# A change to a kernel

A Trainium2 kernel in raw Bass. Each change is traced through the code before it is run; then its result is given, and at the end why.

## The reference

~~~python
import numpy as np
import jax
import jax.numpy as jnp
def _softmax(x, axis=-1):
    return jax.nn.softmax(x, axis=axis)
def _gelu(x):
    return jax.nn.gelu(x, approximate=True)
def _silu(x):
    return jax.nn.silu(x)
def _sigmoid(x):
    return jax.nn.sigmoid(x)
def _layernorm(x, axis=-1, eps=1e-05):
    m = jnp.mean(x, axis=axis, keepdims=True)
    v = jnp.var(x, axis=axis, keepdims=True)
    return (x - m) / jnp.sqrt(v + eps)
def _scatter_add(tgt, idx, src, axis=0):
    return tgt.at[idx].add(src)
def _segment_sum(src, seg, n):
    return jax.ops.segment_sum(src, seg, n)
kernel_name = 'mk_prb_d1_jaxref_r8_fafdae'
def setup_inputs(seed: int=0):
    np.random.seed(seed)
    _w = jnp.asarray
    def _L0_attn_setup():
        import jax, jax.numpy as jnp
        import numpy as np
        import math
        FEATURE_DIM = 16
        NUM_HEADS = 16
        HIDDEN = 128
        HEAD_DIM = HIDDEN // NUM_HEADS
        EPS = 1e-12
        IU, JU = np.triu_indices(FEATURE_DIM, 1)
        RD = math.sqrt(FEATURE_DIM)
        RRD = math.sqrt(RD)
        R2 = math.sqrt(2.0)
        def taylor_feature_map(x):
            x2 = x[..., :, None] * x[..., None, :]
            off = x2[..., IU, JU]
            diag = jnp.square(x)
            ones = jnp.ones_like(x[..., :1])
            return jnp.concatenate([ones, x / RRD, diag / (RD * R2), off / RD], axis=-1)
        key = jax.random.key(seed)
        k0, k1, k2, k3, k4 = jax.random.split(key, 5)
        b, t = (2, 64)
        s = 1.0 / math.sqrt(HIDDEN)
        return {'hidden_states': jax.random.normal(k0, (b, t, HIDDEN), jnp.float32), 'Wq': jax.random.normal(k1, (NUM_HEADS * FEATURE_DIM, HIDDEN), jnp.float32) * s, 'Wk': jax.random.normal(k2, (NUM_HEADS * FEATURE_DIM, HIDDEN), jnp.float32) * s, 'Wv': jax.random.normal(k3, (HIDDEN, HIDDEN), jnp.float32) * s, 'Wo': jax.random.normal(k4, (HIDDEN, HIDDEN), jnp.float32) * s}
    _L0_attn_in = _L0_attn_setup()
    def _L0_ffn_setup():
        import jax, jax.numpy as jnp
        import numpy as np
        B, F, D, H, E, K = (4, 256, 128, 256, 8, 2)
        key = jax.random.key(seed)
        ks = jax.random.split(key, 9)
        sc = lambda k, shape, fan_in: jax.random.normal(k, shape, jnp.float32) * fan_in ** (-0.5)
        return {'x': jax.random.normal(ks[0], (B, F, D), jnp.float32), 'rw1': sc(ks[1], (D, D), D), 'rb1': jnp.zeros((D,), jnp.float32), 'rw2': sc(ks[2], (D, E), D), 'rb2': jnp.zeros((E,), jnp.float32), 'ew1': sc(ks[3], (E, D, H), D), 'eb1': jnp.zeros((E, H), jnp.float32), 'ew2': sc(ks[4], (E, H, D), H), 'eb2': jnp.zeros((E, D), jnp.float32)}
    _L0_ffn_in = _L0_ffn_setup()
    _d = {'L0_attn_hidden_states': _L0_attn_in['hidden_states'], 'L0_attn_Wq': _L0_attn_in['Wq'], 'L0_attn_Wk': _L0_attn_in['Wk'], 'L0_attn_Wv': _L0_attn_in['Wv'], 'L0_attn_Wo': _L0_attn_in['Wo'], 'L0_ffn_rw1': _L0_ffn_in['rw1'], 'L0_ffn_rb1': _L0_ffn_in['rb1'], 'L0_ffn_rw2': _L0_ffn_in['rw2'], 'L0_ffn_rb2': _L0_ffn_in['rb2'], 'L0_ffn_ew1': _L0_ffn_in['ew1'], 'L0_ffn_eb1': _L0_ffn_in['eb1'], 'L0_ffn_ew2': _L0_ffn_in['ew2'], 'L0_ffn_eb2': _L0_ffn_in['eb2']}
    _x0 = _d['L0_attn_hidden_states']
    _d['L0_attn_hidden_states'] = jax.random.normal(jax.random.fold_in(jax.random.key(seed), 1), (8, 256, 128), dtype=_x0.dtype)
    del _x0
    return _d
def reference(L0_attn_hidden_states, L0_attn_Wq, L0_attn_Wk, L0_attn_Wv, L0_attn_Wo, L0_ffn_rw1, L0_ffn_rb1, L0_ffn_rw2, L0_ffn_rb2, L0_ffn_ew1, L0_ffn_eb1, L0_ffn_ew2, L0_ffn_eb2):
    def _L0_attn_ref(hidden_states, Wq, Wk, Wv, Wo):
        import jax, jax.numpy as jnp
        import numpy as np
        import math
        FEATURE_DIM = 16
        NUM_HEADS = 16
        HIDDEN = 128
        HEAD_DIM = HIDDEN // NUM_HEADS
        EPS = 1e-12
        IU, JU = np.triu_indices(FEATURE_DIM, 1)
        RD = math.sqrt(FEATURE_DIM)
        RRD = math.sqrt(RD)
        R2 = math.sqrt(2.0)
        def taylor_feature_map(x):
            x2 = x[..., :, None] * x[..., None, :]
            off = x2[..., IU, JU]
            diag = jnp.square(x)
            ones = jnp.ones_like(x[..., :1])
            return jnp.concatenate([ones, x / RRD, diag / (RD * R2), off / RD], axis=-1)
        b, t, _ = hidden_states.shape
        q = (hidden_states @ Wq.T).reshape(b, t, NUM_HEADS, FEATURE_DIM).transpose(0, 2, 1, 3)
        k = (hidden_states @ Wk.T).reshape(b, t, NUM_HEADS, FEATURE_DIM).transpose(0, 2, 1, 3)
        v = (hidden_states @ Wv.T).reshape(b, t, NUM_HEADS, HEAD_DIM).transpose(0, 2, 1, 3)
        q = taylor_feature_map(q)
        k = taylor_feature_map(k)
        kv = jnp.cumsum(k[..., None, :] * v[..., :, None], axis=2)
        y = jnp.einsum('bhtD,bhtdD->bhtd', q, kv)
        z = jnp.cumsum(k, axis=2)
        denom = jnp.sum(q * z, axis=-1, keepdims=True) + EPS
        y = y / denom
        y = y.transpose(0, 2, 1, 3).reshape(b, t, NUM_HEADS * HEAD_DIM)
        return y @ Wo.T
    def _L0_ffn_ref(x, rw1, rb1, rw2, rb2, ew1, eb1, ew2, eb2):
        import jax, jax.numpy as jnp
        import numpy as np
        B, F, D, H, E, K = (4, 256, 128, 256, 8, 2)
        b, f, d = x.shape
        t = x.reshape(b * f, d)
        logits = jax.nn.silu(t @ rw1 + rb1) @ rw2 + rb2
        vals, idx = jax.lax.top_k(logits, K)
        rows = jnp.arange(t.shape[0])[:, None]
        masked = jnp.full_like(logits, -jnp.inf).at[rows, idx].set(vals)
        w = jax.nn.softmax(masked, axis=1)
        eh = jax.nn.silu(jnp.einsum('td,edh->teh', t, ew1) + eb1[None])
        eo = jnp.einsum('teh,ehd->ted', eh, ew2) + eb2[None]
        y = t + jnp.einsum('te,ted->td', w, eo)
        return y.reshape(b, f, d)
    x = L0_attn_hidden_states
    xn = _layernorm(x, axis=-1)
    x = x + _L0_attn_ref(xn, L0_attn_Wq, L0_attn_Wk, L0_attn_Wv, L0_attn_Wo) + _L0_ffn_ref(xn, L0_ffn_rw1, L0_ffn_rb1, L0_ffn_rw2, L0_ffn_rb2, L0_ffn_ew1, L0_ffn_eb1, L0_ffn_ew2, L0_ffn_eb2)
    return x
_drawn_inputs = setup_inputs
def setup_inputs(seed=0):
    import zlib
    import numpy as np
    out = dict(_drawn_inputs(seed))
    spreads = {'L0_ffn_rb1': (0.0, 0.1),
     'L0_ffn_rb2': (0.0, 0.1),
     'L0_ffn_eb1': (0.0, 0.377),
     'L0_ffn_eb2': (0.0, 0.1)}
    factors = {}
    for name, (base, spread) in spreads.items():
        noise = np.random.default_rng([zlib.crc32(name.encode()), seed]).standard_normal(out[name].shape)
        drawn = base * np.exp(spread * noise) if base else spread * noise
        out[name] = jnp.asarray(drawn.astype(out[name].dtype))
    for name, factor in factors.items():
        out[name] = (out[name] * factor).astype(out[name].dtype)
    return out
~~~

## The kernel

This version passes the check below. Parts that the changes do not touch are left out, as marked.

~~~python
import itertools
from contextlib import ExitStack
import concourse.bass as bass
from concourse import mybir
F32 = mybir.dt.float32
F32R = mybir.dt.float32r
BF16 = mybir.dt.bfloat16
I32 = mybir.dt.int32
U32 = mybir.dt.uint32
ALU = mybir.AluOpType
ACT = mybir.ActivationFunctionType
P = 128
RD = 4.0
EPS_LN = 1e-5
EPS_DEN = 1e-12
def fused_layer(nc, x, wqT, wkT, wvT, woT, rw1, rb1, rw2, rb2, ew1, eb1, ew2, eb2, out):
    B, TB, D = x.shape
    NT = TB // P
    TILES = B * NT
    FD = 16
    H = wqT.shape[1] // FD
    HD = D // H
    HD1 = HD + 1
    E, _, HID = ew1.shape
    NC = HID // P
    PAIRS = H // 2
    NG = H * FD // P
    Q_RUNS = ((0, 1, 2), (0, 1), (0,))
    K_RUNS = ((0,), (0,), (0, 1), (1, 2))
    KS = FD * 6
    STACK_DMAS = len(Q_RUNS) + len(K_RUNS)
    SW = TB + P
    VG = 32
    VROWS = NT * 4
    assert D == P and NT == 2 and PAIRS == E and NC == 2 and NG == 2
    x_v = x.rearrange("b (t p) d -> p (b t) d", p=P)
    out_v = out.rearrange("b (t p) d -> p (b t) d", p=P)
    parts_d = nc.dram_tensor("parts_scratch", (2, NG, 2, 3, P, TB), BF16, kind="Internal").ap()
    gate_d = nc.dram_tensor("gate_scratch", (2, E, TB), F32, kind="Internal").ap()
    with ExitStack() as ctx:
        def sb(name, shape, dt=F32):
            return ctx.enter_context(nc.sbuf_tensor(name, shape, dt))
        def bank(name, shape):
            return ctx.enter_context(nc.psum_tensor(name, shape, F32))
        def sem(name):
            return ctx.enter_context(nc.semaphore(name))
        ident = sb("ident", [P, P])
        warm = sb("warm", [P, 1])
        iota8 = sb("iota8", [P, E])
        den_row = sb("den_row", [P, 8, VG])
        wq_f = sb("wq_f", [P, H * FD])
        wk_f = sb("wk_f", [P, H * FD])
        wv_f = sb("wv_f", [P, D])
        wo_f = sb("wo_f", [P, D])
        rw1_f = sb("rw1_f", [P, D])
        rw2_f = sb("rw2_f", [P, E])
        rb1_c = sb("rb1_c", [P, 1])
# ... lines 58 to 63 left out
        wqk_lo = sb("wqk_lo", [P, 2, H * FD], F32R)
        wv_hi = sb("wv_hi", [P, 8, VG], F32R)
        wv_lo = sb("wv_lo", [P, 8, VG], F32R)
        rw1_hi = sb("rw1_hi", [P, D], F32R)
        rw1_lo = sb("rw1_lo", [P, D], F32R)
# ... lines 69 to 76 left out
        rstd0 = sb("rstd0", [P, TILES])
        minus_half = sb("minus_half", [P, TILES])
        newton = sb("newton", [P, TILES])
        rstd = sb("rstd", [P, TILES])
        xn = sb("xn", [P, 2, NT, D])
        xT_hi = sb("xT_hi", [P, 2, TB], F32R)
        xT_lo = sb("xT_lo", [P, 2, TB], F32R)
        q_stack = sb("q_stack", [KS, 2, H, TB], BF16)
        k_stack = sb("k_stack", [KS, 2, H, TB], BF16)
        v_pad = sb("v_pad", [P, 2, NT, 8, VG])
        v_b = sb("v_b", [P, 2, NT, 8, VG])
        r1T = sb("r1T", [P, 2, TB])
        gate = sb("gate", [P, 2, NT, E])
        oT = sb("oT", [P, 2, TB])
        gate_b = sb("gate_b", [P, 2, E, TB])
        parts = sb("parts", [P, NG, 2, 3, TB], BF16)
        rest = sb("rest", [P, NG, 2, TB])
        gateT = sb("gateT", [E, TB])
        w_att = sb("w_att", [P, PAIRS, 2, SW])
        yn = sb("yn", [P, 2, TB])
        y = sb("y", [P, NT, D])
        yT = sb("yT", [P, TB])
# ... lines 99 to 116 left out
        ps_y = bank("ps_y", [P, 2, TB])
        ps_t = bank("ps_t", [P, 512])
        ps_q = bank("ps_q", [P, 2, TB])
# ... lines 120 to 126 left out
        const_step = sem("const_step")
# ... lines 128 to 154 left out
        q_psum = sem("q_psum")
        part_h_done = sem("part_h_done")
        rest_done = sem("rest_done")
        part_m_done = sem("part_m_done")
        parts_ready = sem("parts_ready")
        parts_stored = [sem(f"parts_stored{g}") for g in range(NG)]
        stack_in = [sem(f"stack_in{g}") for g in range(NG)]
        s_psum = sem("s_psum")
        square_done = sem("square_done")
        one_added = sem("one_added")
        mask_done = sem("mask_done")
        pv_done = sem("pv_done")
        h_psum = sem("h_psum")
        silu_done = sem("silu_done")
        h_hi_done = sem("h_hi_done")
        h_lo_done = sem("h_lo_done")
        o_psum = sem("o_psum")
        o_weighed = sem("o_weighed")
        o_added = sem("o_added")
        yn_ready = sem("yn_ready")
        num_psum = sem("num_psum")
        den_step = sem("den_step")
# ... lines 177 to 182 left out
        ROUTE_STEPS = 9
        HALF = PAIRS // 2
        STATS_LATER = 3 * TILES // 4
        SMALL_DMAS = 3
        proj = [(wqk_hi[:, 0, :], wqk_lo[:, 0, :], wq_f[:, :]), (wqk_hi[:, 1, :], wqk_lo[:, 1, :], wk_f[:, :]),
                (rw1_hi[:, :], rw1_lo[:, :], rw1_f[:, :])]
        wv_pairs = wv_f[:, :].rearrange("p (g i d) -> p g i d", i=2, d=HD)
        proj += [(wv_hi[:, :, i * HD1:i * HD1 + HD], wv_lo[:, :, i * HD1:i * HD1 + HD], wv_pairs[:, :, i, :])
                 for i in range(2)]
        def for_batches(eng, batch):
            batch(0, 0, False, True)
            with eng.Fori(0, B // 2 - 1) as i:
                batch(i * 2 + 1, 1, True, True)
                batch(i * 2 + 2, 0, True, True)
            batch(B - 1, 1, True, False)
        def wait_used(eng, what, n):
            if not isinstance(n, int) or n > 0:
                eng.wait_ge(what, n)
        def qk_psum(b, g):
            return ps_y[:, :, :] if isinstance(b, int) and b == 0 and g == 1 else ps_q[:, :, :]
        block = ctx.enter_context(nc.Block())
        @block.sync
        def _(sp):
            sp.dma_start(x_all[:, 0:NT, :], x_v[:, 0:NT, :]).then_inc(first_x_in, 16)
            for n, (dst, src) in enumerate(((wq_f, wqT), (wk_f, wkT), (rw1_f, rw1), (wv_f, wvT))):
                sp.dma_start(dst[:, :], src).then_inc(proj_in[n], 16)
            for dst, src in ((rb1_c, rb1), (rw2_f, rw2), (rb2_b, rb2.to_broadcast([P, E]))):
                sp.dma_start(dst[:, :], src).then_inc(small_in, 16)
            sp.dma_start(x_all[:, NT:TILES, :], x_v[:, NT:TILES, :]).then_inc(other_x_in, 16)
            sp.dma_start(ew1_f[:, :, :], ew1.rearrange("e d h -> d e h")).then_inc(ew1_in, 16)
            for dst, src in ((eb1_c, eb1), (eb2_c, eb2), (wo_f, woT)):
                sp.dma_start(dst[:, :], src).then_inc(late_in, 16)
            def load_ew2(half):
                experts = slice(half * E // 2, (half + 1) * E // 2)
                sp.dma_start(ew2_f[:, NC * experts.start:NC * experts.stop, :],
                             ew2[experts, :, :].rearrange("e (c p) d -> p (e c) d", p=P)).then_inc(ew2_in[half], 16)
            def store_parts(b, r):
                for g in range(NG):
# ... lines 221 to 254 left out
            def store(b):
                sp.wait_ge(sum_added, b + 2)
                sp.nop(nofuse=True)
                sp.dma_start(out_v[:, bass.ds(b * NT, NT), :], x_all[:, bass.ds(b * NT, NT), :]).then_inc(out_stored, 16)
            store_parts(0, 0)
# ... lines 260 to 262 left out
            spread_gate(0, 0, 0)
            def batch(b, r, has_last, has_next):
                if has_next:
                    store_parts(b + 1, 1 - r)
                    load_stacks(b + 1, 1 - r, b * PAIRS)
                    spread_gate(b + 1, 1 - r, b * E)
                if has_last:
                    store(b - 1)
            for_batches(sp, batch)
            store(B - 1)
            sp.wait_ge(out_stored, 16 * B)
        @block.gpsimd
        def _(pool):
            pool.memset(minus_half[:, :], -0.5).then_inc(const_step, 1)
            pool.memset(ident[:, :], 0.0).then_inc(const_step, 1)
            pool.memset(den_row[:, :, :], 0.0).then_inc(const_step, 1)
            pool.wait_ge(const_step, 3)
            pool.affine_select(out=ident[:, :], in_=ident[:, :], compare_op=ALU.not_equal, fill=1.0,
                               base=0, pattern=[[-1, P]], channel_multiplier=1).then_inc(const_step, 1)
            pool.memset(den_row[:, :, HD:2 * HD1:HD1], 1.0).then_inc(const_step, 1)
            for w in (wv_hi, wv_lo):
                pool.memset(w[:, :, :].bitcast(F32), 0.0).then_inc(const_step, 1)
            pool.memset(v_b[:, :, :, :, :], 0.0).then_inc(const_step, 1)
            pool.iota(iota8[:, :], pattern=[[1, E]], base=0, channel_multiplier=0,
                      allow_small_or_imprecise_dtypes=True).then_inc(const_step, 1)
            def residual(b, r):
                pool.wait_ge(xn_ready, NT * (b + 1))
                pool.nop(nofuse=True)
                pool.tensor_tensor(x_all[:, bass.ds(b * NT, NT), :], x_all[:, bass.ds(b * NT, NT), :],
                                   xn[:, r, :, :], ALU.add).then_inc(residual_ready, 1)
            def part_l(b, g):
                pool.wait_ge(part_m_done, b * NG + (g + 1))
                pool.tensor_tensor(parts[:, g, :, 2, :], rest[:, g, :, :], parts[:, g, :, 1, :],
                                   ALU.subtract).then_inc(parts_ready, 1)
            def power(t0, t1, n):
                pool.wait_ge(var_done, n)
                pool.tensor_tensor(rstd0[:, t0:t1], var_eps[:, t0:t1], minus_half[:, t0:t1],
                                   ALU.pow).then_inc(pow_done, 1)
            def low_weights(e):
                pool.wait_ge(ew2_hi_done, e + 1)
                pool.tensor_tensor(ew2_lo[:, NC * e:NC * (e + 1), :], ew2_f[:, NC * e:NC * (e + 1), :],
                                   ew2_hi[:, NC * e:NC * (e + 1), :].bitcast(F32),
                                   ALU.subtract).then_inc(ew2_lo_done, 1)
            def mask(b, k):
                pool.wait_ge(one_added, b * PAIRS + (k + 1))
                pool.nop(nofuse=True)
                for j in range(2):
                    diag = w_att[:, k, j, :].rearrange("p (n q) -> p n q", q=P)[:, 0:3:2, :]
                    last = pool.affine_select(out=diag, in_=diag, compare_op=ALU.is_ge, fill=0.0, base=0,
                                              pattern=[[0, 2], [1, P]], channel_multiplier=-1)
                last.then_inc(mask_done, 1)
            def add_expert(b, r, e):
                pool.wait_ge(o_weighed, b * E + (e + 1))
                if e > 1:
                    pool.wait_ge(o_added, b * (E - 1) + (e - 1))
                pool.tensor_tensor(oT[:, r, :], oT[:, r, :], weighed[:, e % 2, :], ALU.add).then_inc(o_added, 1)
            power(0, NT, 1)
            for n, (hi, lo, w) in enumerate(proj):
                pool.wait_ge(w_hi_done, n + 1)
                pool.tensor_tensor(lo, w, hi.bitcast(F32), ALU.subtract).then_inc(w_lo_done, 1)
            power(NT, 2 * NT, 2)
            for e in range(E // 2):
                low_weights(e)
            power(2 * NT, STATS_LATER, 3)
            def batch(b, r, has_last, has_next):
                for k in range(PAIRS):
                    if has_next and k == 3:
                        part_l(b + 1, 1)
                    if not has_last and k == 6:
                        power(STATS_LATER, TILES, 3 + 2)
                    if not has_last and k < E // 2:
                        low_weights(E // 2 + k)
                    mask(b, k)
                    if k >= 3:
                        add_expert(b, r, k - 2)
                    elif has_last and k < 2:
                        add_expert(b - 1, 1 - r, E - 2 + k)
                    if has_next and k == 2:
                        part_l(b + 1, 0)
                    if k == 5:
                        residual(b, r)
            for_batches(pool, batch)
            add_expert(B - 1, 1, E - 2)
            add_expert(B - 1, 1, E - 1)
        @block.scalar
        def _(act):
            def split_proj(n):
                if n < len(proj_in):
                    act.wait_ge(proj_in[n], 16)
                if n == 3:
                    act.wait_ge(const_step, 7)
                act.activation(proj[n][0], proj[n][2], ACT.Copy).then_inc(w_hi_done, 1)
            def split_ew1(e):
                act.activation(ew1_hi[:, e, :], ew1_f[:, e, :], ACT.Copy).then_inc(ew1_hi_done, 1)
            def split_ew2(e):
                act.activation(ew2_hi[:, NC * e:NC * (e + 1), :], ew2_f[:, NC * e:NC * (e + 1), :],
                               ACT.Copy).then_inc(ew2_hi_done, 1)
            def xT(b, r):
                act.wait_ge(xT_psum, b + 1)
                act.activation(xT_hi[:, r, :], ps_t[:, 0:TB], ACT.Copy).then_inc(xT_hi_done, 1)
            def part_h(b, g):
                act.wait_ge(q_psum, b * NG + (g + 1))
                wait_used(act, parts_stored[g], b * 16)
                act.activation(parts[:, g, :, 0, :], qk_psum(b, g), ACT.Copy).then_inc(part_h_done, 1)
            def part_m(b, g):
                act.wait_ge(rest_done, b * NG + (g + 1))
                act.activation(parts[:, g, :, 1, :], rest[:, g, :, :], ACT.Copy).then_inc(part_m_done, 1)
            def r1(b, r):
                act.wait_ge(r1_psum, b + 1)
                act.activation(r1T[:, r, :], ps_t[:, 0:TB], ACT.Silu, bias=rb1_c[:, 0:1]).then_inc(r1_ready, 1)
            def tanh(b):
                act.wait_ge(route_step, b * ROUTE_STEPS + 7)
                act.activation(th[:, :], gap[:, :], ACT.Tanh, scale=0.5).then_inc(tanh_done, 1)
            def gate_T(b):
                act.wait_ge(gateT_psum, b + 1)
                wait_used(act, gate_stored, b * 16)
                act.activation(gateT[:, :], ps_t[0:E, 0:TB], ACT.Copy).then_inc(gateT_ready, 1)
            act.wait_ge(const_step, 1)
            act.activation(warm[:, :], minus_half[:, 0:1], ACT.Silu)
            split_proj(0)
            split_proj(1)
            xT(0, 0)
            split_proj(2)
            split_proj(3)
            split_proj(4)
            part_h(0, 0)
            part_m(0, 0)
            part_h(0, 1)
# ... lines 391 to 393 left out
            act.wait_ge(ew1_in, 16)
            split_ew1(0)
            split_ew1(1)
            tanh(0)
            for e in range(2, E):
                split_ew1(e)
            act.wait_ge(ew2_in[0], 16)
            for e in range(E // 2):
# ... lines 402 to 404 left out
            def square(b, k):
                act.wait_ge(s_psum, b * PAIRS + (k + 1))
                if k % HALF == 0:
                    wait_used(act, pv_done, b * 2 - 1 + k // HALF)
                act.activation(w_att[:, k, :, :], ps_s[:, :, 0:SW], ACT.Square, bias=1.0,
                               scale=1.0 / RD).then_inc(square_done, 1)
            def silu(b, e):
                act.wait_ge(h_psum, b * E + (e + 1))
                wait_used(act, h_lo_done, b * E + max(e - 1, 0))
                for c in range(NC):
                    last = act.activation(h_f[:, e % 2, c, :], ps_h[:, e % 2, c * TB:(c + 1) * TB], ACT.Silu,
                                          bias=eb1_c[:, e * NC + c:e * NC + c + 1])
                last.then_inc(silu_done, 1)
            def leave(b):
                act.wait_ge(pv_done, b * 2 + 2)
                wait_used(act, num_psum, b)
                act.activation(yn[:, :, :], ps_y[:, :, :], ACT.Copy).then_inc(yn_ready, 1)
            def y_T(b):
                act.wait_ge(yT_psum, b + 1)
                wait_used(act, out_psum, b)
                act.activation(yT[:, :], ps_q[:, 0, :], ACT.Copy).then_inc(yT_ready, 1)
            def batch(b, r, has_last, has_next):
                for k in range(PAIRS):
                    if has_next and k in (2, 3):
                        part_m(b + 1, k - 2)
                    square(b, k)
                    silu(b, k)
                    if not has_last and k < E // 2:
                        if k == 0:
                            act.wait_ge(ew2_in[1], 16)
                        split_ew2(E // 2 + k)
                    if has_next:
                        if k == 0:
                            xT(b + 1, 1 - r)
                        if k in (1, 2):
                            part_h(b + 1, k - 1)
                        if k == 1:
                            r1(b + 1, 1 - r)
                        if k == 3:
                            tanh(b + 1)
                        if k == 5:
                            gate_T(b + 1)
                    if has_last:
                        if k == 1:
                            leave(b - 1)
                        if k == 5:
                            y_T(b - 1)
# ... lines 452 to 455 left out
        def _(dve):
            ln_steps = itertools.count(1)
            def ordered(instruction):
                instruction.then_inc(ln_step, 1)
                dve.wait_ge(ln_step, next(ln_steps))
            def variance(t0, t1):
                for t in range(t0, t1):
                    last = dve.bn_stats(stats[:, t, :], x_all[:, t, :])
                ordered(last)
                for t in range(t0, t1):
                    last = dve.bn_aggr(mv[:, t, :], stats[:, t, :])
                ordered(last)
                dve.tensor_scalar(var_eps[:, t0:t1], mv[:, t0:t1, 1], EPS_LN, None, ALU.add).then_inc(var_done, 1)
            def deviation(t0, t1, n):
                dve.wait_ge(pow_done, n)
                s, v, c = rstd0[:, t0:t1], var_eps[:, t0:t1], newton[:, t0:t1]
                ordered(dve.tensor_tensor(c, s, s, ALU.mult))
                ordered(dve.tensor_tensor(c, c, v, ALU.mult))
                ordered(dve.tensor_scalar(c, c, -0.5, 1.5, ALU.mult, ALU.add))
                ordered(dve.tensor_tensor(rstd[:, t0:t1], s, c, ALU.mult))
            def normalise(b, r):
                for t in range(NT):
                    dve.tensor_scalar(xn[:, r, t, :], x_all[:, bass.ds(b * NT + t, 1), :].squeeze(1),
                                      mv[:, bass.ds(b * NT + t, 1), 0:1].squeeze(1),
                                      rstd[:, bass.ds(b * NT + t, 1)],
                                      ALU.subtract, ALU.mult).then_inc(xn_ready, 1)
# ... lines 482 to 484 left out
            normalise(0, 0)
            def split_ew1(e):
                dve.wait_ge(ew1_hi_done, e + 1)
                dve.tensor_tensor(ew1_lo[:, e, :], ew1_f[:, e, :], ew1_hi[:, e, :].bitcast(F32),
                                  ALU.subtract).then_inc(ew1_lo_done, 1)
            def xT(b, r):
                dve.wait_ge(xT_hi_done, b + 1)
                dve.tensor_tensor(xT_lo[:, r, :], ps_t[:, 0:TB], xT_hi[:, r, :].bitcast(F32),
                                  ALU.subtract).then_inc(xT_lo_done, 1)
            def qk_rest(b, g):
                dve.wait_ge(part_h_done, b * NG + (g + 1))
                wait_used(dve, parts_ready, (b - 1) * NG + (g + 1))
                dve.tensor_tensor(rest[:, g, :, :], qk_psum(b, g), parts[:, g, :, 0, :],
                                  ALU.subtract).then_inc(rest_done, 1)
            def route_choose(b):
                def step(n):
                    dve.wait_ge(route_step, b * ROUTE_STEPS + n)
                dve.wait_ge(lg_psum, b + 1)
                dve.tensor_tensor(lg[:, :, :], ps_t[:, 0:NT * E].rearrange("p (t e) -> p t e", e=E),
                                  rb2_b[:, :].unsqueeze(1).to_broadcast([P, NT, E]), ALU.add).then_inc(lg_read, 1)
                dve.wait_ge(lg_read, b + 1)
                dve.nop(nofuse=True)
                for t in range(NT):
                    dve.max(top[:, t, :], lg[:, t, :]).then_inc(route_step, 1)
                step(2)
                dve.tensor_tensor(gap[:, :], top[:, :, 0], top[:, :, 1], ALU.subtract)
                for t in range(NT):
                    dve.max_index(topi[:, t, :], top[:, t, :], lg[:, t, :]).then_inc(route_step, 1)
                step(4)
                dve.tensor_copy(topf[:, :, :], topi[:, :, 0:2]).then_inc(route_step, 1)
                step(5)
                dve.tensor_tensor(hot[:, :, :, :].rearrange("p t j e -> p (t j) e"),
                                  iota8[:, :].unsqueeze(1).to_broadcast([P, NT * 2, E]),
                                  topf[:, :, :].rearrange("p t j -> p (t j)").unsqueeze(2).to_broadcast([P, NT * 2, E]),
                                  ALU.is_equal).then_inc(route_step, 2)
            def route_weigh(b, r):
                dve.wait_ge(tanh_done, b + 1)
                dve.tensor_scalar(w12[:, :, 0], th[:, :], 0.5, 0.5, ALU.mult, ALU.add)
                dve.tensor_scalar(w12[:, :, 1], th[:, :], -0.5, 0.5, ALU.mult, ALU.add).then_inc(route_step, 1)
                dve.wait_ge(route_step, b * ROUTE_STEPS + 8)
                dve.tensor_tensor(hotw[:, :, :, :].rearrange("p t j e -> p (t j) e"),
                                  hot[:, :, :, :].rearrange("p t j e -> p (t j) e"),
                                  w12[:, :, :].rearrange("p t j -> p (t j)").unsqueeze(2).to_broadcast([P, NT * 2, E]),
                                  ALU.mult).then_inc(route_step, 1)
                dve.wait_ge(route_step, b * ROUTE_STEPS + 9)
                dve.tensor_tensor(gate[:, r, :, :], hotw[:, :, 0, :], hotw[:, :, 1, :],
                                  ALU.add).then_inc(gate_ready, 1)
            def v(b, r):
                dve.wait_ge(v_psum, b + 1)
                dve.tensor_tensor(v_b[:, r, :, :, HD1:2 * HD1].rearrange("p t g d -> p (t g) d"),
                                  ps_t[:, :].rearrange("p (n c) -> p n c", c=VG)[:, :, HD1:2 * HD1],
                                  den_row[:, 0:1, HD1:2 * HD1].to_broadcast([P, NT * 8, HD1]), ALU.add)
                dve.tensor_tensor(v_pad[:, r, :, :, :].rearrange("p t g c -> p t (g c)"),
                                  ps_t[:, :].rearrange("p (t c) -> p t c", t=NT),
                                  den_row[:, :, :].rearrange("p g c -> p (g c)").unsqueeze(1).to_broadcast([P, NT, 8 * VG]),
                                  ALU.add).then_inc(v_ready, 1)
            xT(0, 0)
            dve.wait_ge(const_step, 9)
            for g in range(NG):
                qk_rest(0, g)
                dve.wait_ge(part_m_done, g + 1)
                dve.tensor_tensor(parts[:, g, :, 2, :], rest[:, g, :, :], parts[:, g, :, 1, :],
                                  ALU.subtract).then_inc(parts_ready, 1)
            dve.wait_ge(small_in, 16 * SMALL_DMAS)
            dve.wait_ge(other_x_in, 16)
            route_choose(0)
            for e in range(2):
                split_ew1(e)
            variance(NT, 2 * NT)
            route_weigh(0, 0)
            v(0, 0)
            deviation(NT, 2 * NT, 2)
            for e in range(2, E):
                split_ew1(e)
            variance(2 * NT, STATS_LATER)
            dve.wait_ge(late_in, 16 * 3)
            dve.nop(nofuse=True).then_inc(sum_added, 1)
            def split_h(b, e):
                dve.wait_ge(silu_done, b * E + (e + 1))
                wait_used(dve, o_psum, b * E + max(e - 1, 0))
                dve.tensor_copy(h_hi[:, e % 2, :, :], h_f[:, e % 2, :, :]).then_inc(h_hi_done, 1)
                dve.wait_ge(h_hi_done, b * E + (e + 1))
                dve.tensor_tensor(h_lo[:, e % 2, :, :], h_f[:, e % 2, :, :], h_hi[:, e % 2, :, :].bitcast(F32),
                                  ALU.subtract).then_inc(h_lo_done, 1)
            def weigh(b, r, e):
                if e == 0:
                    dve.wait_ge(gate_in, (b + 1) * 16)
                    dst = oT[:, r, :]
                else:
                    dst = weighed[:, e % 2, :]
                    if e > 2:
                        dve.wait_ge(o_added, b * (E - 1) + (e - 2))
                    else:
                        wait_used(dve, o_added, b * (E - 1))
                dve.wait_ge(o_psum, b * E + (e + 1))
                dve.scalar_tensor_tensor(out=dst, in0=ps_o[:, 0:TB], scalar=eb2_c[:, e:e + 1],
                                         in1=gate_b[:, r, e, :], op0=ALU.add, op1=ALU.mult).then_inc(o_weighed, 1)
            def add_one(b, k):
                dve.wait_ge(square_done, b * PAIRS + (k + 1))
                dve.tensor_scalar(w_att[:, k, :, :], w_att[:, k, :, :], 1.0, None, ALU.add).then_inc(one_added, 1)
            def divide(b):
                dve.wait_ge(num_psum, b + 1)
                num = ps_q[:, :, :].rearrange("p t (g c) -> p (t g) c", c=VG)[:, :, 0:2 * HD1].rearrange(
                    "p g (i d) -> p g i d", d=HD1)
                dve.tensor_scalar(den[:, :, :], num[:, :, :, HD], 2 * EPS_DEN, None, ALU.add).then_inc(den_step, 1)
                dve.wait_ge(den_step, b * 2 + 1)
                dve.reciprocal(rden[:, :, :], den[:, :, :]).then_inc(den_step, 1)
                dve.wait_ge(den_step, b * 2 + 2)
                dve.tensor_tensor(y[:, :, :].rearrange("p t (g i d) -> p (t g) i d", i=2, d=HD), num[:, :, :, 0:HD],
                                  rden[:, :, :].unsqueeze(3).to_broadcast([P, VROWS * 2, 2, HD]),
                                  ALU.mult).then_inc(y_ready, 1)
            def add_out(b):
                dve.wait_ge(out_psum, b + 1)
                dve.wait_ge(residual_ready, b + 1)
                dve.nop(nofuse=True)
                res = x_all[:, bass.ds(b * NT, NT), :]
                dve.tensor_tensor(res, ps_t[:, 0:TB].rearrange("p (t d) -> p t d", d=D), res,
                                  ALU.add).then_inc(sum_added, 1)
            def batch(b, r, has_last, has_next):
                for k in range(PAIRS):
                    if has_next and k == 0:
                        wait_used(dve, residual_ready, b)
                        wait_used(dve, xT_psum, b)
                        normalise(b + 1, 1 - r)
                    if k > 0:
                        split_h(b, k - 1)
                    elif has_last:
                        split_h(b - 1, E - 1)
                    if k > 1:
                        weigh(b, r, k - 2)
                    elif has_last:
                        weigh(b - 1, 1 - r, E - 2 + k)
                    add_one(b, k)
                    if not has_last:
                        if k in (4, 5):
                            n = (TILES - STATS_LATER) // 2
                            variance(STATS_LATER + (k - 4) * n, STATS_LATER + (k - 3) * n)
                        if k == 7:
                            deviation(2 * NT, TILES, 4)
                    if has_next:
                        if k == 0:
                            xT(b + 1, 1 - r)
                        if k in (1, 2):
                            qk_rest(b + 1, k - 1)
                        if k == 3:
                            route_choose(b + 1)
                        if k == 4:
                            route_weigh(b + 1, 1 - r)
                            v(b + 1, 1 - r)
                    if has_last:
                        if k == 4:
                            divide(b - 1)
                        if k == 7:
                            add_out(b - 1)
# ... lines 639 to 645 left out
        def _(pe):
            def mm3(dst, lhs, rhs, start=True, stop=True, **kw):
                pe.matmul(dst, lhs[0], rhs[0], start=start, stop=False, **kw)
                pe.matmul(dst, lhs[0], rhs[1], start=False, stop=False, **kw)
                return pe.matmul(dst, lhs[1], rhs[0], start=False, stop=stop, **kw)
            def xT_of(r, cols=slice(0, TB)):
                return xT_hi[:, r, cols], xT_lo[:, r, cols]
            def xT(b, r):
                pe.wait_ge(xn_ready, NT * (b + 1))
                wait_used(pe, sum_added, b - 1)
                wait_used(pe, gateT_ready, b)
                for t in range(NT):
                    last = pe.transpose(ps_t[:, t * P:(t + 1) * P], xn[:, r, t, :], ident[:, :])
                last.then_inc(xT_psum, 1)
            def r1(b, r):
                mm3(ps_t[:, 0:TB], (rw1_hi[:, :], rw1_lo[:, :]), xT_of(r)).then_inc(r1_psum, 1)
            def logits(b, r):
                pe.wait_ge(r1_ready, b + 1)
                for t in range(NT):
                    last = pe.matmul(ps_t[:, t * E:(t + 1) * E], r1T[:, r, t * P:(t + 1) * P], rw2_f[:, :],
                                     start=True, stop=True)
                last.then_inc(lg_psum, 1)
            def v(b, r):
                pe.wait_ge(lg_read, b + 1)
                w = [s[:, :, :].rearrange("p g c -> p (g c)") for s in (wv_hi, wv_lo)]
                for t in range(NT):
                    last = mm3(ps_t[:, t * TB:(t + 1) * TB], xT_of(r, slice(t * P, (t + 1) * P)), w)
                last.then_inc(v_psum, 1)
            def gate_T(b, r):
                pe.wait_ge(v_ready, b + 1)
                pe.wait_ge(gate_ready, b + 1)
                for t in range(NT):
                    last = pe.transpose(ps_t[0:E, t * P:(t + 1) * P], gate[:, r, t, :], ident[:, :])
                last.then_inc(gateT_psum, 1)
            def qk(b, r, g):
                if g == 0:
                    pe.wait_ge(xT_lo_done, b + 1)
                elif not isinstance(b, int) or b > 0:
                    pe.wait_ge(rest_done, b * NG + g)
                for m in range(2):
                    w = [s[:, m, g * P:(g + 1) * P] for s in (wqk_hi, wqk_lo)]
                    last = mm3(qk_psum(b, g)[:, m, :], w, xT_of(r))
                last.then_inc(q_psum, 1)
            def scores(b, r, k):
                wait_used(pe, square_done, b * PAIRS + k)
                for j in range(2):
                    h = 2 * k + j
                    pe.matmul(ps_s[:, j, 0:TB], k_stack[:, r, h, 0:P], q_stack[:, r, h, :], start=True, stop=True)
                    last = pe.matmul(ps_s[:, j, TB:SW], k_stack[:, r, h, P:TB], q_stack[:, r, h, P:TB],
                                     start=True, stop=True)
                last.then_inc(s_psum, 1)
            def weigh_v(b, r, half):
                if half == 0:
                    wait_used(pe, yn_ready, b)
                pe.wait_ge(mask_done, b * PAIRS + HALF * (half + 1))
                for j in (1, 0):
                    for t, cols in ((0, slice(0, TB)), (1, slice(TB, SW))):
                        for g in range(HALF):
                            k = HALF * half + g
                            if j == 0:
                                w = v_pad[:, r, t, k, 0:HD1]
                            else:
                                w = v_b[:, r, t, k, :]
                            dst = ps_y[VG * g:VG * g + (VG if j == 1 else HD1), half, t * P:TB]
                            last = pe.matmul(dst, w, w_att[:, k, j, cols], start=(j == 1 and t == 0),
                                             stop=(j == 0 and t == 1), skip_group_check=True)
                last.then_inc(pv_done, 1)
            def hidden(b, r, e):
                wait_used(pe, silu_done, b * E + max(e - 1, 0))
                for c in range(NC):
                    w = [s[:, e, c * P:(c + 1) * P] for s in (ew1_hi, ew1_lo)]
                    last = mm3(ps_h[:, e % 2, c * TB:(c + 1) * TB], w, xT_of(r))
                last.then_inc(h_psum, 1)
            def expert_out(b, e):
                pe.wait_ge(h_lo_done, b * E + (e + 1))
                wait_used(pe, o_weighed, b * E + e)
                for c in range(NC):
                    w = [s[:, e * NC + c, :] for s in (ew2_hi, ew2_lo)]
                    last = mm3(ps_o[:, 0:TB], w, (h_hi[:, e % 2, c, :], h_lo[:, e % 2, c, :]),
                               start=(c == 0), stop=(c == NC - 1))
                last.then_inc(o_psum, 1)
            def num_T(b):
                pe.wait_ge(yn_ready, b + 1)
                pe.wait_ge(rest_done, b_groups(b))
                for t in range(NT):
                    for a in range(2):
                        last = pe.transpose(ps_q[:, t, a * P:(a + 1) * P], yn[:, a, t * P:(t + 1) * P], ident[:, :])
                last.then_inc(num_psum, 1)
            def b_groups(b):
                return min(NG * (b + 3), NG * B) if isinstance(b, int) else NG * (b + 3)
            def sum_out(b, r, last_batch):
                pe.wait_ge(o_added, (b + 1) * (E - 1))
                pe.wait_ge(yT_ready, b + 1)
                if not last_batch:
                    pe.wait_ge(gateT_ready, b + 3)
                for t in range(NT):
                    pe.matmul(ps_t[:, t * D:(t + 1) * D], oT[:, r, t * P:(t + 1) * P], ident[:, :],
                              start=True, stop=False)
                    last = pe.matmul(ps_t[:, t * D:(t + 1) * D], yT[:, t * P:(t + 1) * P], wo_f[:, :],
                                     start=False, stop=True)
                last.then_inc(out_psum, 1)
            def y_T(b):
                pe.wait_ge(y_ready, b + 1)
                for t in range(NT):
                    last = pe.transpose(ps_q[:, 0, t * P:(t + 1) * P], y[:, t, :], ident[:, :])
                last.then_inc(yT_psum, 1)
            pe.wait_ge(const_step, 4)
            xT(0, 0)
            pe.wait_ge(w_lo_done, 2)
            for g in range(NG):
                qk(0, 0, g)
            pe.wait_ge(w_lo_done, 3)
            r1(0, 0)
            pe.wait_ge(small_in, 16 * SMALL_DMAS)
            logits(0, 0)
            pe.wait_ge(w_lo_done, 5)
            v(0, 0)
            gate_T(0, 0)
            def batch(b, r, has_last, has_next):
                if not has_last:
                    pe.wait_ge(ew1_lo_done, 1)
                    hidden(b, r, 0)
                for k in range(PAIRS):
                    if k % HALF == 0:
                        pe.wait_ge(stack_in[k // HALF], (b + 1) * (16 * STACK_DMAS))
                    scores(b, r, k)
                    if k > 1:
                        if not has_last:
                            pe.wait_ge(ew2_lo_done, k - 1)
                        expert_out(b, k - 2)
                    elif has_last:
                        expert_out(b - 1, E - 2 + k)
                    if has_last or k > 0:
                        if not has_last:
                            pe.wait_ge(ew1_lo_done, k + 1)
                        hidden(b, r, k)
                    if has_last:
                        if k == 3:
                            num_T(b - 1)
                        if k == 5:
                            y_T(b - 1)
                    if k == 4:
                        weigh_v(b, r, 0)
                    if has_next:
                        if k == 0:
                            xT(b + 1, 1 - r)
                        if k in (1, 2):
                            qk(b + 1, 1 - r, k - 1)
                    if has_last and k == 1:
                        weigh_v(b - 1, 1 - r, 1)
                    if has_next:
                        if k == 1:
                            r1(b + 1, 1 - r)
                        if k == 2:
                            logits(b + 1, 1 - r)
                        if k == 3:
                            v(b + 1, 1 - r)
                        if k == 5:
                            gate_T(b + 1, 1 - r)
                    if has_last and k == 6:
                        sum_out(b - 1, 1 - r, not has_next)
            for_batches(pe, batch)
            expert_out(B - 1, E - 2)
            weigh_v(B - 1, 1, 1)
            expert_out(B - 1, E - 1)
            num_T(B - 1)
            y_T(B - 1)
            sum_out(B - 1, 1, True)
def kernel(**inputs):
    import numpy as np
    import concourse.bacc as bacc
    from concourse.bass_utils import run_bass_kernel_spmd
    g = {k: np.asarray(v) for k, v in inputs.items()}
    A, M = "L0_attn_", "L0_ffn_"
    E, _, HID = g[M + "ew1"].shape
    def heads_inside(w):
        return w.reshape(-1, 8, 16, w.shape[1]).transpose(0, 2, 1, 3).reshape(w.shape)
    laid = {
        "x": g[A + "hidden_states"],
        "wqT": heads_inside(g[A + "Wq"]).T, "wkT": heads_inside(g[A + "Wk"]).T, "wvT": g[A + "Wv"].T, "woT": g[A + "Wo"].T,
        "rw1": g[M + "rw1"], "rb1": g[M + "rb1"].reshape(-1, 1),
        "rw2": g[M + "rw2"], "rb2": g[M + "rb2"].reshape(1, -1),
        "ew1": g[M + "ew1"],
        "eb1": g[M + "eb1"].reshape(E * (HID // P), P).T,
        "ew2": g[M + "ew2"], "eb2": g[M + "eb2"].T,
    }
    nc = bacc.Bacc("TRN2", target_bir_lowering=False, num_devices=1)
    arrays, args = {}, []
    for name, a in laid.items():
        arrays[name] = np.ascontiguousarray(a)
        args.append(nc.dram_tensor(name, a.shape, mybir.dt.from_np(a.dtype), kind="ExternalInput").ap())
    args.append(nc.dram_tensor("out", laid["x"].shape, F32, kind="ExternalOutput").ap())
    fused_layer(nc, *args)
    r = run_bass_kernel_spmd(nc, [arrays], core_ids=[0])
    return r.results[0]["out"]
~~~

## The check

Each version is built for the chip and then run in the instruction-level simulator with its race detector on. The run must end, and the outputs must be finite and agree with the reference within bounds. A version can fail by a data race, a semaphore race, a deadlock, NaN or inf, wrong values, a read of memory that it has not written, or a refusal by the build. The simulator fills memory that was never written with NaN and refuses most reads of bytes that still belong to an earlier tile.

## Change 1, to the kernel above

~~~diff
--- before.py
+++ after.py
@@ -45,6 +45,8 @@
         def sem(name):
             return ctx.enter_context(nc.semaphore(name))
         ident = sb("ident", [P, P])
+        before = sb("before", [P, P])
+        ones = sb("ones", [P, P])
         warm = sb("warm", [P, 1])
         iota8 = sb("iota8", [P, E])
         den_row = sb("den_row", [P, 8, VG])
@@ -161,7 +163,6 @@
         stack_in = [sem(f"stack_in{g}") for g in range(NG)]
         s_psum = sem("s_psum")
         square_done = sem("square_done")
-        one_added = sem("one_added")
         mask_done = sem("mask_done")
         pv_done = sem("pv_done")
         h_psum = sem("h_psum")
@@ -275,10 +276,14 @@
         def _(pool):
             pool.memset(minus_half[:, :], -0.5).then_inc(const_step, 1)
             pool.memset(ident[:, :], 0.0).then_inc(const_step, 1)
+            pool.memset(before[:, :], 1.0).then_inc(const_step, 1)
+            pool.memset(ones[:, :], 1.0).then_inc(const_step, 1)
             pool.memset(den_row[:, :, :], 0.0).then_inc(const_step, 1)
-            pool.wait_ge(const_step, 3)
+            pool.wait_ge(const_step, 5)
             pool.affine_select(out=ident[:, :], in_=ident[:, :], compare_op=ALU.not_equal, fill=1.0,
                                base=0, pattern=[[-1, P]], channel_multiplier=1).then_inc(const_step, 1)
+            pool.affine_select(out=before[:, :], in_=before[:, :], compare_op=ALU.is_ge, fill=0.0,
+                               base=0, pattern=[[1, P]], channel_multiplier=-1).then_inc(const_step, 1)
             pool.memset(den_row[:, :, HD:2 * HD1:HD1], 1.0).then_inc(const_step, 1)
             for w in (wv_hi, wv_lo):
                 pool.memset(w[:, :, :].bitcast(F32), 0.0).then_inc(const_step, 1)
@@ -304,7 +309,7 @@
                                    ew2_hi[:, NC * e:NC * (e + 1), :].bitcast(F32),
                                    ALU.subtract).then_inc(ew2_lo_done, 1)
             def mask(b, k):
-                pool.wait_ge(one_added, b * PAIRS + (k + 1))
+                pool.wait_ge(square_done, b * PAIRS + (k + 1))
                 pool.nop(nofuse=True)
                 for j in range(2):
                     diag = w_att[:, k, j, :].rearrange("p (n q) -> p n q", q=P)[:, 0:3:2, :]
@@ -350,7 +355,7 @@
                 if n < len(proj_in):
                     act.wait_ge(proj_in[n], 16)
                 if n == 3:
-                    act.wait_ge(const_step, 7)
+                    act.wait_ge(const_step, 10)
                 act.activation(proj[n][0], proj[n][2], ACT.Copy).then_inc(w_hi_done, 1)
             def split_ew1(e):
                 act.activation(ew1_hi[:, e, :], ew1_f[:, e, :], ACT.Copy).then_inc(ew1_hi_done, 1)
@@ -539,7 +544,7 @@
                                   den_row[:, :, :].rearrange("p g c -> p (g c)").unsqueeze(1).to_broadcast([P, NT, 8 * VG]),
                                   ALU.add).then_inc(v_ready, 1)
             xT(0, 0)
-            dve.wait_ge(const_step, 9)
+            dve.wait_ge(const_step, 12)
             for g in range(NG):
                 qk_rest(0, g)
                 dve.wait_ge(part_m_done, g + 1)
@@ -579,9 +584,6 @@
                 dve.wait_ge(o_psum, b * E + (e + 1))
                 dve.scalar_tensor_tensor(out=dst, in0=ps_o[:, 0:TB], scalar=eb2_c[:, e:e + 1],
                                          in1=gate_b[:, r, e, :], op0=ALU.add, op1=ALU.mult).then_inc(o_weighed, 1)
-            def add_one(b, k):
-                dve.wait_ge(square_done, b * PAIRS + (k + 1))
-                dve.tensor_scalar(w_att[:, k, :, :], w_att[:, k, :, :], 1.0, None, ALU.add).then_inc(one_added, 1)
             def divide(b):
                 dve.wait_ge(num_psum, b + 1)
                 num = ps_q[:, :, :].rearrange("p t (g c) -> p (t g) c", c=VG)[:, :, 0:2 * HD1].rearrange(
@@ -614,7 +616,6 @@
                         weigh(b, r, k - 2)
                     elif has_last:
                         weigh(b - 1, 1 - r, E - 2 + k)
-                    add_one(b, k)
                     if not has_last:
                         if k in (4, 5):
                             n = (TILES - STATS_LATER) // 2
@@ -724,12 +725,17 @@
                     last = mm3(ps_o[:, 0:TB], w, (h_hi[:, e % 2, c, :], h_lo[:, e % 2, c, :]),
                                start=(c == 0), stop=(c == NC - 1))
                 last.then_inc(o_psum, 1)
-            def num_T(b):
+            def num_T(b, r):
                 pe.wait_ge(yn_ready, b + 1)
                 pe.wait_ge(rest_done, b_groups(b))
                 for t in range(NT):
                     for a in range(2):
-                        last = pe.transpose(ps_q[:, t, a * P:(a + 1) * P], yn[:, a, t * P:(t + 1) * P], ident[:, :])
+                        pe.matmul(ps_q[:, t, a * P:(a + 1) * P], yn[:, a, t * P:(t + 1) * P], ident[:, :],
+                                  start=True, stop=False, skip_group_check=True)
+                    for keys in range(t + 1):
+                        last = pe.matmul(ps_q[:, t, :], before[:, :] if keys == t else ones[:, :],
+                                         v_pad[:, r, keys, :, :].rearrange("p g c -> p (g c)"), start=False,
+                                         stop=(keys == t), skip_group_check=True)
                 last.then_inc(num_psum, 1)
             def b_groups(b):
                 return min(NG * (b + 3), NG * B) if isinstance(b, int) else NG * (b + 3)
@@ -749,7 +755,7 @@
                 for t in range(NT):
                     last = pe.transpose(ps_q[:, 0, t * P:(t + 1) * P], y[:, t, :], ident[:, :])
                 last.then_inc(yT_psum, 1)
-            pe.wait_ge(const_step, 4)
+            pe.wait_ge(const_step, 7)
             xT(0, 0)
             pe.wait_ge(w_lo_done, 2)
             for g in range(NG):
@@ -781,7 +787,7 @@
                         hidden(b, r, k)
                     if has_last:
                         if k == 3:
-                            num_T(b - 1)
+                            num_T(b - 1, 1 - r)
                         if k == 5:
                             y_T(b - 1)
                     if k == 4:
@@ -808,7 +814,7 @@
             expert_out(B - 1, E - 2)
             weigh_v(B - 1, 1, 1)
             expert_out(B - 1, E - 1)
-            num_T(B - 1)
+            num_T(B - 1, 1)
             y_T(B - 1)
             sum_out(B - 1, 1, True)
 def kernel(**inputs):
~~~

### Trace

1. The hunks in order.
 - Two new SBUF tiles, `before` and `ones`, each [128,128] F32: 512 B per partition apiece.
 - The semaphore `one_added` is removed.
 - Pool start-up gains two memsets and one `affine_select`; its wait goes 3→5.
 - `mask` waits on `square_done` instead of `one_added`.
 - The ACT wait on `const_step` goes 7→10, the DVE wait 9→12.
 - DVE's `add_one` and its call are removed.
 - `num_T(b, r)` replaces transposes into `ps_q` by matmuls with `ident`, then adds `before`/`ones` times `v_pad[:, r, keys]`.
 - The PE wait goes 4→7, and both `num_T` calls gain a buffer index.

2. `const_step` recounted: minus_half 1, ident 2, before 3, ones 4, den_row 5. Pool waits for 5, then select ident 6, select before 7, den_row ones 8, wv_hi 9, wv_lo 10, v_b 11, iota 12. ACT's wait before its split into `wv_hi` covers both weight memsets: 10. DVE needs iota and v_b: 12. PE needs ident, before and ones: 7. All agree, and both selects run after the wait for 5, which covers their inputs.

3. Does `before` hold the right triangle? The value at partition p, column q is `q - p`, kept at 1.0 where it is >= 0 and filled with 0 otherwise. As lhsT in `lhsT.T @ rhs`, output row q sums keys p <= q. That is the causal sum inside a diagonal block. For t=0, keys=0 uses `before`. For t=1, keys=0 uses `ones` and keys=1 uses `before`. Hence queries 128..255 receive all 128 earlier keys plus the triangle, as required.

4. The algebra. Before the change a weight was (1+s/4)^2 + 1, masked. Now the square alone is masked, and the unit part should come from the prefix sum of `v_pad`. Its columns are 32·k + c for pair k. `den_row[:, :, HD:2 * HD1:HD1]` puts ones at c=8 and 17, and columns 18..31 are zero through the zeroed weights. The yn columns a·128 + 32·g + c equal 32·(4a+g) + c. The two layouts coincide, and both heads of a pair are in `v_pad`.

5. Operands: `yn`, `ident`, `before`, `ones` and `v_pad` are F32 in SBUF, and the output is F32 in PSUM. Each moving operand is 128 or 256 columns, below the 512 limit. `ps_q` is [128, 2, 256] F32 = 2048 B, exactly one bank per partition.

6. Is the mask still ordered behind its writer? `square(b,k)` increments `square_done` to 8b+k+1, and Pool waits for that value before its in-place select. Off-diagonal columns are touched only by ACT now; `weigh_v` waits on `mask_done`, behind which stands Pool's wait on the square. The reuse at b+1 is held by `pv_done`. `scores` shares `square_done` only as a reader. No hole appears here.

7. The removed DVE wait on `square_done`: does another DVE write lean on it? At k=0, `xT(b+1)` overwrites `xT_lo[1-r]`, last read by `hidden(b-1,7)`. `split_h(b-1,7)` comes first on DVE and waits for `silu_done` 8b, hence for that matmul. `qk_rest` has `part_h_done` and `parts_ready`; `weigh` has `o_added` and `o_psum`; `divide` has `num_psum`. The removal leaves these closed.

8. The moved read of `v_pad`. In batch b, `num_T(b-1, 1-r)` runs at k=3 and reads buffer 1-r. DVE overwrites that buffer in `v(b+1,1-r)` at k=4. That write waits for `v_psum` b+2, incremented by PE's `v(b+1)` at k=3, which follows `num_T` in PE program order. The Trainium skill's TensorE page states that MATMULs start and complete in program order, so the reads are over. The tail call uses b=7, buffer 1, and nothing rewrites it. The producer side was met earlier: `gate_T` waited on `v_ready` for that batch.

9. Now the accumulation flags in `num_T`. The loop is `for a in range(2): pe.matmul(ps_q[:, t, a * P:(a + 1) * P], ..., start=True, stop=False, ...)`, followed by `start=False` over `ps_q[:, t, :]`. Do the two starts disturb one another? The Trainium skill's PSUM page says a `first_mm` matmul clears the written-bits of the entire 2 KiB bank on the quadrants its output touches, while leaving data alone. Each of these outputs covers all 128 partitions, thus all four quadrants.

10. By hand for t=0:
 - a=0: all bits of the bank are cleared, columns 0..127 are written with transposed yn, and their bits are set.
 - a=1: all bits of the bank are cleared again, including 0..127. Columns 128..255 are written and set.
 - keys=0, `start=False`, columns 0..255: on 0..127 the bit is clear, so the prefix sum overwrites yn; on 128..255 the bit is set, so it adds.

 For t=1 (bank columns 256..511): a=0 sets 256..383, and a=1 clears them and sets 384..511. keys=0 with `ones` overwrites 256..383 and adds on 384..511. keys=1 with `before` then adds everywhere. The squared part for a=0 is lost at both t. The t=0 data, complete by then, survives t=1's clears.

11. Is this the same pattern as other groups that pass? `sum_out` finishes each t's group before starting the next. `weigh_v` opens four groups in four different quadrants. `mm3` closes one group before another starts. Only the new `num_T` leaves a=0 open under the start of a=1.

12. The consequence: for pairs 0..3 (heads 0..7), numerator and denominator become plain prefix sums, with denominator equal to the key count, 1 to 256. `divide` yields the causal mean of v instead of the weighted one. With 16 features of about unit size, s/4 is about one, so real weights vary strongly. Query 0 is unaffected, while early queries after it shift by a sizeable share of v. Results are finite, since the denominator is at least 1. Every batch is hit.

13. Other `ps_q` accesses: `num_T` waits `rest_done` for batch b+2's groups, covering DVE's reads, and ACT's `part_h` precedes those through `part_h_done`. `y_T` follows `divide` through `y_ready`. No bank conflict arises. Parts of `load_stacks`, `spread_gate` and `store_parts` are left out and are not judged.

14. Weighing: counts, ordering and layout close. The double `start=True` within one bank loses half the attention heads' squared term on every schedule, with no ordering fault and no NaN. Forecast: the run ends with finite outputs that miss the reference.

Verdict before the run: it gives wrong values (chance of passing: 6 in 100).

### Result

The version gave wrong values.

~~~text
output 0 (8, 256, 128): relative error 4.097e-02 (under 2e-2 is asked for); farthest at (0, 1, 26): -1.5792957544326782 for -0.49049249291419983
~~~

## Trying a fix

Steps 9 and 10 found this fault: both starts in `num_T` clear the bank. The relative error 4.097e-02 against 2e-2, farthest at (0, 1, 26), fits it: row 1 is an early query. The `a == 1` matmul must not clear the bits that `a == 0` set.

~~~diff
--- before.py
+++ after.py
@@ -732,5 +732,5 @@
                     for a in range(2):
                         pe.matmul(ps_q[:, t, a * P:(a + 1) * P], yn[:, a, t * P:(t + 1) * P], ident[:, :],
-                                  start=True, stop=False, skip_group_check=True)
+                                  start=(a == 0), stop=False, skip_group_check=True)
                     for keys in range(t + 1):
                         last = pe.matmul(ps_q[:, t, :], before[:, :] if keys == t else ones[:, :],
~~~

The start at `a == 0` clears the bank, so the `a == 1` matmul finds its own columns clear and overwrites them. Both halves then carry set bits, and the prefix matmuls add to both. The start at `t == 1` clears bits only after the columns of `t == 0` are complete. No semaphore, tile or instruction count changes. The remaining risk is a second numerical fault hidden by the first, which the recounted layout and weights make unlikely. Chance of passing: 94 in 100.

The patched version passed the check.

The pass confirms that one start per t in `num_T` is enough. The patch cures the fault, adds no wait and gives up no part of the change. The run tests one simulated schedule and does not test the left-out DMA helpers alone; the patched version was not run on a chip. Of the printed places, `weigh_v` needs no such mend: its starts within a half lie in separate quadrants, and half 0 is complete before half 1 starts.

## Why change 1 failed

The deciding rule is on the Trainium skill's PSUM page: a matmul with `first_mm` clears the written-bits of the whole 2 KiB bank in the quadrants it touches and leaves the data. A later matmul without it overwrites wherever the bit is clear. Before the change nothing accumulated onto the transposes in `ps_q`, so lost bits did no harm there.

A chip would be harmed too: the page reports the clearing as measured on trn2, raising no error. This kernel was not run there.

The trace in hindsight. The forecast was right. Steps 9 and 10 decided it, by applying the whole-bank clear to the order a=0, a=1, prefix sum. The recount agrees: `const_step` reaches 12 after the iota, with PE needing 7 and ACT 10; `ps_q` is 2 × 256 × 4 = 2048 B. The pass of the patched version, with no race or hang reported, is consistent with the orderings closed in steps 6, 7, 8 and 13, and with the algebra and layout of steps 3 and 4. Step 12's estimate that real weights vary strongly was a judgement from input scale; the failing run shows only that the error was large enough to exceed the bound. Step 13 left the omitted DMA helpers unjudged.

To carry over. When a change accumulates onto several regions of one PSUM bank, list every `start=True` in that bank and quadrant in issue order. With `skip_group_check=True`, as here, any region still due a `start=False` matmul after another region's start in the same bank and quadrant will be overwritten by the first such matmul instead of added to.
